# A change to a kernel

A Trainium2 kernel in Tile for eight cores. Each change is traced through the code before it is run; then its result is given, and at the end why.

## The inputs

From the reference program:

~~~python
kernel_name = 'mk_prb_d1_jaxref_r8_00d929'
~~~

The reference program's inputs, by name, type and shape, before any split over the cores:

~~~text
L0_attn_x: bfloat16 [32, 256, 128]
L0_attn_Wq: bfloat16 [128, 128]
L0_attn_bq: bfloat16 [128]
L0_attn_Wk: bfloat16 [128, 128]
L0_attn_bk: bfloat16 [128]
L0_attn_Wv: bfloat16 [128, 128]
L0_attn_bv: bfloat16 [128]
L0_attn_Wm: bfloat16 [128, 128]
L0_attn_bm: bfloat16 [128]
L0_ffn_w_ln1: bfloat16 [128]
L0_ffn_Wq: bfloat16 [128, 1024]
L0_ffn_Wkva: bfloat16 [128, 48]
L0_ffn_Wkvb: bfloat16 [16, 512]
L0_ffn_Wo: bfloat16 [1024, 128]
L0_ffn_w_ln2: bfloat16 [128]
L0_ffn_Wgate: bfloat16 [128, 8]
L0_ffn_expert_bias: bfloat16 [8]
L0_ffn_Wg: bfloat16 [8, 128, 64]
L0_ffn_Wu: bfloat16 [8, 128, 64]
L0_ffn_Wd: bfloat16 [8, 64, 128]
L0_ffn_sWg: bfloat16 [1, 128, 64]
L0_ffn_sWu: bfloat16 [1, 128, 64]
L0_ffn_sWd: bfloat16 [1, 64, 128]
~~~

## The kernel

This version passes the check below. Parts that the changes do not touch are left out, as marked.

~~~python
import numpy as np
from concourse import mybir, bass
from concourse import libnrt
F32 = mybir.dt.float32
BF = mybir.dt.bfloat16
FH = mybir.dt.float16
AL = mybir.AluOpType
AF = mybir.ActivationFunctionType
AX = mybir.AxisListType
PE, ACT, POOL, DVE, SP = (mybir.EngineType.PE, mybir.EngineType.Activation, mybir.EngineType.Pool,
                          mybir.EngineType.DVE, mybir.EngineType.SP)
NB = 4
EPS = 1e-5
ORDER = [(k, b) for b in range(4) for k in "MA"]
def input_shard_spec():
    return {"L0_attn_x": (("core_a", "core_b", "hbm"), None, None)}
def _consts():
    t = np.arange(256.0)
    f = 1.0 / 100000.0 ** (np.arange(0, 32, 2) / 32.0)
    ang = np.outer(np.repeat(f, 2), t)
    c, s = np.cos(ang), np.sin(ang)
    s[0::2] *= -1.0
    ident = np.eye(128)
    tq = np.concatenate([c, s, c, s], 0)
    tk = np.concatenate([np.tile(c, (4, 1)), np.tile(s, (4, 1))], 1)
    p = np.arange(128)
    hm = (p[:, None] // 8 == np.arange(16)[None, :]).astype(float)
    neg = np.where(np.arange(16)[None, None, :] > p[:, None, None], -60000.0, 0.0)
    neg = np.broadcast_to(neg, (128, 16, 16)).reshape(128, 256)
    tri = np.where(p[:, None] > p[None, :], -60000.0, 0.0)
    bd = np.zeros((128, 4, 8))
    for g in range(4):
        for q in range(128):
            bd[q, g, (4 * g + q // 32) % 8] = 1.0
    c0 = np.concatenate([ident, bd.reshape(128, 32)], 1).astype(np.float16)
    c1 = np.concatenate([tk, tq], 1).astype(np.float16)
    c2 = np.concatenate([hm, neg, tri], 1).astype(np.float16)
    return c0, c1, c2
def kernel(tc, ins, outs):
    nc = tc.nc
    I = {k[3:]: v for k, v in ins.items()}
# ... lines 42 to 47 left out
    kd = nc.dram_tensor("kd", [128, 1024], FH)
    md = nc.dram_tensor("md", [NB, 32, 128], FH)
    cd = nc.dram_tensor("cd", [NB, 8, 256], FH)
    from contextlib import ExitStack
    with ExitStack() as st:
# ... lines 53 to 55 left out
        pp = st.enter_context(tc.sbuf_pool(name="pp", bufs=5))
        psS = st.enter_context(tc.psum_pool(name="psS", bufs=2))
        psV = st.enter_context(tc.psum_pool(name="psV", bufs=2))
        psM = st.enter_context(tc.psum_pool(name="psM", bufs=2))
        def misc():
            return psM.tile([128, 512], F32, tag="m", name="m")
        fl = lambda ap: ap.rearrange("p a b -> p (a b)")
        def load(name, shape, ap, eng, dt=BF):
            t = cp.tile(shape, dt, name=name)
            eng.dma_start(out=t[:], in_=ap)
            return t
        x = cp.tile([128, 8, 128], BF, name="x")
# ... lines 68 to 71 left out
        wq = load("wq", [128, 16, 64], I["ffn_Wq"].rearrange("c (h d) -> c h d", h=16), nc.scalar)
        c1 = load("c1", [128, c1_np.shape[1]], c1_d[:, :], nc.scalar, FH)
        wkva = load("wkva", [128, 48], I["ffn_Wkva"][:, :], nc.sync)
        w1 = load("w1", [128, 1], I["ffn_w_ln1"].rearrange("(p o) -> p o", o=1), nc.sync)
        wkvb = load("wkvb", [16, 512], I["ffn_Wkvb"][:, :], nc.sync)
        for b in range(1, NB):
# ... lines 78 to 80 left out
        awv = load("awv", [128, 128], I["attn_Wv"][:, :], nc.sync)
        abq = load("abq", [128, 1], I["attn_bq"].rearrange("(p o) -> p o", o=1), nc.sync)
        abk = load("abk", [128, 1], I["attn_bk"].rearrange("(p o) -> p o", o=1), nc.sync)
        abv = load("abv", [1, 128], I["attn_bv"].rearrange("(o p) -> o p", o=1), nc.sync)
        c2 = load("c2", [128, c2_np.shape[1]], c2_d[:, :], nc.sync, FH)
        wo = cp.tile([128, 4, 128], BF, name="wo")
        for j in range(4):
            nc.sync.dma_start(out=wo[32 * j:32 * j + 32, :, :],
                              in_=I["ffn_Wo"].rearrange("(g j x) c -> j x g c", j=4, x=64)[j, 0:32])
        w2 = load("w2", [128, 1], I["ffn_w_ln2"].rearrange("(p o) -> p o", o=1), nc.sync)
        wgate = load("wgate", [128, 8], I["ffn_Wgate"][:, :], nc.sync)
        ebias = load("ebias", [1, 8], I["ffn_expert_bias"].rearrange("(o p) -> o p", o=1), nc.sync)
        wg = load("wg", [128, 8, 64], I["ffn_Wg"].rearrange("e c i -> c e i"), nc.sync)
        wu = load("wu", [128, 8, 64], I["ffn_Wu"].rearrange("e c i -> c e i"), nc.sync)
        swg = load("swg", [128, 64], I["ffn_sWg"][0], nc.sync)
        swu = load("swu", [128, 64], I["ffn_sWu"][0], nc.sync)
        wd = load("wd", [128, 4, 128], I["ffn_Wd"].rearrange("(r s) i c -> (s i) r c", s=2), nc.sync)
        swd = load("swd", [64, 128], I["ffn_sWd"][0], nc.sync)
        awm = load("awm", [128, 128], I["attn_Wm"][:, :], nc.sync)
        abm = load("abm", [1, 128], I["attn_bm"].rearrange("(o p) -> o p", o=1), nc.sync)
        ident = c0[:, 0:128]
        bd = c0[:, 128:160].rearrange("p (g i) -> p g i", g=4)
        tk = c1[:, 0:512]
        tq = c1[:, 512:768]
        hm = c2[:, 0:16]
        neg = c2[:, 16:272]
        tri = c2[:, 272:400]
        ones1 = cp.tile([1, 128], BF, name="ones1")
        mhalf = cp.tile([128, 16], F32, name="mhalf")
        VL = cp.tile([128, 8, 17], FH, name="VL")
        WLm = cp.tile([128, 4, 2, 4, 16], BF, name="WLm")
        junk = cp.tile([128, 512], BF, name="junk")
        QS = cp.tile([128, 4, 1024], FH, name="QS")
        KS = cp.tile([128, 4, 1024], FH, name="KS")
        V1 = cp.tile([128, 8, 16, 9], FH, name="V1")
        QR = cp.tile([128, 8, 1024], FH, name="QR")
        QL = cp.tile([128, 2, 1024], FH, name="QL")
        KR = cp.tile([128, 1024], FH, name="KR")
        KL = cp.tile([128, 4, 1024], FH, name="KL")
        QP = cp.tile([128, 1024], FH, name="QP")
        KP = cp.tile([128, 1024], FH, name="KP")
        xn = cp.tile([128, 8, 128], FH, name="xn")
        hn = cp.tile([128, 8, 128], FH, name="hn")
        xnT = cp.tile([128, 8, 128], FH, name="xnT")
        hT = cp.tile([128, 8, 128], FH, name="hT")
        zT = cp.tile([128, 8, 128], FH, name="zT")
        x2 = cp.tile([128, 8, 128], F32, name="x2")
        acc = cp.tile([128, 8, 128], FH, name="acc")
        fin = cp.tile([128, 8, 128], BF, name="fin")
        land = cp.tile([128, 8, 8, 128], BF, name="land")
        R = cp.tile([128, 2, 8, 16], F32, name="R")
        w1f = cp.tile([128, 1], F32, name="w1f")
        w2f = cp.tile([128, 1], F32, name="w2f")
        abqf = cp.tile([128, 1], F32, name="abqf")
        abkf = cp.tile([128, 1], F32, name="abkf")
        mvs = cp.tile([128, 8, 2], F32, name="mvs")
        rr_ = cp.tile([128, 8, 2], F32, name="rr_")
# ... lines 138 to 155 stand in the diff
        wqn = cp.tile([128, 16, 32], BF, name="wqn")
        WR = cp.tile([128, 8, 2, 2, 32], BF, name="WR")
        WKa = cp.tile([128, 4, 32], BF, name="WKa")
        WKb = cp.tile([128, 4, 32], BF, name="WKb")
        WQL = cp.tile([128, 2, 2, 64], FH, name="WQL")
# ... lines 161 to 271 stand in the diff
                for s in range(2):
                    rp = slice(64 * s, 64 * s + 64)
                    nc.tensor.matmul(S[:, s, oc], KL[rp, v, kc], QL[rp, i, qc], start=False, stop=False)
            tri_mask(S)
            return S
        def qk_A(b, p):
            S = psS.tile([128, 2, 512], F32, tag="s", name="s")
            g, jj = p // 2, 2 * (p % 2)
            for kb in range(2):
                kc = slice(256 * b + 128 * kb, 256 * b + 128 * kb + 128)
                qc = slice(256 * b + 128 * kb, 256 * b + 256)
                oc = slice(256 * kb, 256 + 128 * kb)
                for s in range(2):
                    rp = slice(32 * (jj + s), 32 * (jj + s) + 9)
# ... lines 286 to 365 stand in the diff
            lgv = mg[:, 0:16].rearrange("p (t e) -> p t e", t=2)
            sel = wk.tile([128, 2, 8], F32, name="sel")
# ... lines 368 to 429 stand in the diff
                for pr in range(4):
                    nc.tensor.matmul(oo, H[:, pr, 128 * t:128 * t + 128], wdf[:, pr, :], start=(pr == 0), stop=False)
                nc.tensor.matmul(oo, H[0:64, 4, 128 * t:128 * t + 128], wdh[:], start=False, stop=False)
# ... lines 433 to 440 stand in the diff
                me = int(arm) % 128
                at = lambda k: libnrt.logical_to_physical_core_id(arm.logical - r + k, arm.node_id_4)
                if r:
                    if b < NB:
                        sl = slice(2 * b, 2 * b + 2)
                        dst = libnrt.PhysicalAddress.from_phys(at(0), node_id=arm.node_id_4)
                        cc.remote_dma(land[:, r, sl, :], fin[:, sl, :], remote_sem=cc.sems[b], pid=dst.pnc, routing_id=dst.rid,
                                      dma_engine_mask=libnrt.get_dma_mask_from_physical(me, at(0)))
                else:
                    if b == 0:
                        cc.wait_entry_barrier(synchronizes=[])
                    if b < NB:
                        nc.sync.dma_start(out=out[b].rearrange("(t p) c -> p t c", p=128), in_=fin[:, 2 * b:2 * b + 2, :])
                    if b > 0:
                        c = b - 1
                        sl = slice(2 * c, 2 * c + 2)
                        n = sum(bin(libnrt.get_dma_mask_from_physical(at(k), me)).count("1") for k in range(1, 8))
                        cc.wait_inc(cc.sems[c], n, acquire=[land[:, 1:8, sl, :]])
                        for t in range(2):
# ... lines 460 to 472 stand in the diff
            nc.gpsimd.memset(WLm[:], 0.0)
# ... lines 474 to 594 stand in the diff
~~~

## The check

Each version is built for the chip and then run in the instruction-level simulator with its race detector on. The run must end, and the outputs must be finite and agree with the reference within bounds. A version can fail by a data race, a semaphore race, a deadlock, NaN or inf, wrong values, a read of memory that it has not written, or a refusal by the build. The simulator fills memory that was never written with NaN and refuses most reads of bytes that still belong to an earlier tile. Tile gives a tile its slot at its first write; tiles of one tag take their slots in the order in which the code first writes them, while other ready work may be reordered; a deadlock over slots is found when the kernel is built. The race detector takes semaphore waits and drains, with what follows from them, as order. Queue order serves between TensorE's matmuls and transposes, except in the row-tile case below; on another engine it does not order a compute instruction's write after an earlier compute instruction's read, whatever the distance. It also counts as data races, when nothing orders them, two engines on one PSUM bank and 32-partition quadrant, reads included; two matmuls from different row tiles of one tiling mode into one bank and quadrant; and two Pool instructions in which different Q7 cores both read or both write the same 16 partitions, the cores being counted from each operand's start partition. A wait on an engine's compute instruction covers its earlier compute instructions. Most reads of SBUF or PSUM bytes last written under another tensor's name are refused, padding included.

## Change 1, to the kernel above

~~~diff
--- before.py
+++ after.py
@@ -138,18 +138,23 @@
         rr0 = cp.tile([128, 8, 2], F32, name="rr0")
         nm = cp.tile([128, 8, 2], F32, name="nm")
         def stats(t0, t1):
+            n = t1 - t0
             for t in range(t0, t1):
+                yield D(.3)
                 bs = wk.tile([128, 6], F32, name="bs")
                 nc.vector.bn_stats(bs[:], x[:, t, :])
                 nc.vector.bn_aggr(mvs[:, t, :], bs[:])
-            n = t1 - t0
+            yield D(.15)
             nc.vector.tensor_scalar(rr0[:, t0:t1, 0], mvs[:, t0:t1, 1], EPS, None, AL.add)
             nc.vector.tensor_scalar(rr0[:, t0:t1, 1], mvs[:, t0:t1, 1], 1.0 + EPS, EPS * EPS, AL.mult, AL.add)
+            yield G(.34 + .32 * n)
             nc.gpsimd.tensor_tensor(rr_[:, t0:t1, :], rr0[:, t0:t1, :], mhalf[:, 0:2 * n].rearrange("p (a b) -> p a b", b=2), AL.pow)
+            yield D(.08)
             nc.vector.scalar_tensor_tensor(nm[:, t0:t1, :], rr_[:, t0:t1, :], -1.0, mvs[:, t0:t1, 0:1].broadcast_to([128, n, 2]), AL.mult, AL.mult)
         def norm(b, eng):
             for dst, i in ((hn, 1), (xn, 0)):
                 for k in (2 * b, 2 * b + 1):
+                    yield D(.23) if eng is nc.vector else G(.43)
                     eng.tensor_scalar(dst[:, k, :], x[:, k, :], rr_[:, k, i:i + 1], nm[:, k, i:i + 1], AL.mult, AL.add)
         identb = cp.tile([128, 128], BF, name="identb")
         wqT = cp.tile([128, 4, 128], BF, name="wqT")
@@ -161,111 +166,140 @@
         BD = cp.tile([128, 4, 8, 16], BF, name="BD")
         WVO = cp.tile([128, 2, 128], FH, name="WVO")
         def xpose(b):
+            yield P(512, 4, alloc=1)
             mt = misc()
             mh = mt[:].bitcast(FH)
             for t in range(2):
                 nc.tensor.transpose(mh[:, 128 * t:128 * t + 128], hn[:, 2 * b + t, :], ident)
+            for t in range(2):
                 nc.tensor.transpose(mh[:, 256 + 128 * t:256 + 128 * t + 128], xn[:, 2 * b + t, :], ident)
             sl = slice(2 * b, 2 * b + 2)
+            yield D(.26, need=[("f0",)])
             nc.vector.tensor_scalar(fl(hT[:, sl, :]), mh[:, 0:256], w1f[:], None, AL.mult)
+            yield D(.2, free=1, post=("xnT", b))
             nc.vector.tensor_copy(fl(xnT[:, sl, :]), mh[:, 256:512])
-        def mla_proj(b):
-            sl = slice(2 * b, 2 * b + 2)
+        def kproj(b):
             tok = slice(256 * b, 256 * b + 256)
-            h = fl(hT[:, sl, :])
+            h = fl(hT[:, 2 * b:2 * b + 2, :])
+            yield P(512, 2, alloc=1)
             mk = misc()
             nc.tensor.matmul(mk[:, 0:256], fl(WKa[:]), h, start=True, stop=True)
             nc.tensor.matmul(mk[:, 256:512], fl(WKb[:]), h, start=True, stop=True)
+            yield D(.6, free=1)
             tmp = wk.tile([128, 2, 256], F32, name="ktmp")
             nc.vector.tensor_tensor(fl(tmp[:]), mk[:], tk, AL.mult)
+            yield G(.68, post=("KR", b)) if b else D(.34, post=("KR", b))
             (nc.gpsimd if b else nc.vector).tensor_tensor(KR[:, tok], tmp[:, 0, :], tmp[:, 1, :], AL.add)
-            yield
-            yield from rope(b, 0)
-            for v in range(2):
-                ml = misc()
-                for u in range(2):
-                    nc.tensor.matmul(ml[:, 256 * u:256 * u + 256], WLm[:, 2 * v + u].rearrange("p a b c -> p (a b c)"), h, start=True, stop=True)
-                nc.scalar.copy(KL[:, 2 * v:2 * v + 2, tok], ml[:].rearrange("p (i t) -> p i t", i=2))
-                yield
+        def rope(b, rr):
+            tok = slice(256 * b, 256 * b + 256)
+            h = fl(hT[:, 2 * b:2 * b + 2, :])
+            yield P(512, 2, alloc=1)
+            mr = misc()
+            for u in range(2):
+                nc.tensor.matmul(mr[:, 256 * u:256 * u + 256], WR[:, 2 * rr + u].rearrange("p a b c -> p (a b c)"), h, start=True, stop=True)
+            yield D(.6, free=1, post=("QR", b, rr))
+            nc.vector.tensor_tensor(QR[:, 2 * rr:2 * rr + 2, tok], mr[:].rearrange("p (i t) -> p i t", i=2),
+                                    tq.unsqueeze(1).broadcast_to([128, 2, 256]), AL.mult)
+        def klproj(b, v):
+            tok = slice(256 * b, 256 * b + 256)
+            h = fl(hT[:, 2 * b:2 * b + 2, :])
+            yield P(512, 2, alloc=1)
+            ml = misc()
+            for u in range(2):
+                nc.tensor.matmul(ml[:, 256 * u:256 * u + 256], WLm[:, 2 * v + u].rearrange("p a b c -> p (a b c)"), h, start=True, stop=True)
+            yield A_(.48, free=1, post=("KL", b, v))
+            nc.scalar.copy(KL[:, 2 * v:2 * v + 2, tok], ml[:].rearrange("p (i t) -> p i t", i=2))
+        def qlproj(b):
+            tok = slice(256 * b, 256 * b + 256)
+            h = fl(hT[:, 2 * b:2 * b + 2, :])
+            yield P(512, 2, alloc=1)
             mq = misc()
             for i in range(2):
                 nc.tensor.matmul(mq[:, 256 * i:256 * i + 256], fl(WQL[:, i]), h, start=True, stop=True)
+            yield A_(.48, free=1, post=("QL", b))
             nc.scalar.copy(QL[:, :, tok], mq[:].rearrange("p (i t) -> p i t", i=2))
-            yield
+        def vlproj(b):
+            sl = slice(2 * b, 2 * b + 2)
+            yield P(32, 2, alloc=1)
             ml = misc()
             for t in range(2):
                 nc.tensor.matmul(ml[:, 16 * t:16 * t + 16], hT[:, 2 * b + t, :], wkva[:, 0:16], start=True, stop=True)
+            yield D(.1, free=1, post=("VL", b))
             nc.vector.tensor_copy(VL[:, sl, 0:16], ml[:, 0:32].rearrange("p (t r) -> p t r", t=2))
-            yield
+        def mla_proj(b):
+            yield from kproj(b)
+            yield from rope(b, 0)
+            yield from klproj(b, 0)
+            yield from qlproj(b)
+            yield from klproj(b, 1)
+            yield from vlproj(b)
             for rr in range(1, 4):
                 yield from rope(b, rr)
-        def rope(b, rr):
-            tok = slice(256 * b, 256 * b + 256)
-            h = fl(hT[:, 2 * b:2 * b + 2, :])
-            mr = misc()
-            for u in range(2):
-                nc.tensor.matmul(mr[:, 256 * u:256 * u + 256], WR[:, 2 * rr + u].rearrange("p a b c -> p (a b c)"), h, start=True, stop=True)
-            nc.vector.tensor_tensor(QR[:, 2 * rr:2 * rr + 2, tok], mr[:].rearrange("p (i t) -> p i t", i=2),
-                                    tq.unsqueeze(1).broadcast_to([128, 2, 256]), AL.mult)
-            yield
-        def proj(b):
-            norm(b, nc.gpsimd)
-            yield
-            xpose(b)
-            yield
-            yield from mla_proj(b)
         def attn1_proj(b):
             sl = slice(2 * b, 2 * b + 2)
             tok = slice(256 * b, 256 * b + 256)
             h = fl(xnT[:, sl, :])
+            yield P(512, 2, alloc=1, need=[("xnT", b)])
             mk = misc()
             nc.tensor.matmul(mk[:, 0:256], awk[:], h, start=True, stop=True)
             nc.tensor.matmul(mk[:, 256:512], awq[:], h, start=True, stop=True)
+            yield A_(.36)
             nc.scalar.activation(KP[:, tok], mk[:, 0:256], AF.Identity, bias=abkf[:])
+            nc.sync.dma_start(out=kd[:, tok], in_=KP[:, tok])
+            yield A_(.36, free=1)
             nc.scalar.activation(QP[:, tok], mk[:, 256:512], AF.Identity, bias=abqf[:])
-            nc.sync.dma_start(out=kd[:, tok], in_=KP[:, tok])
             nc.sync.dma_start(out=qd[:, tok], in_=QP[:, tok])
             for j in range(4):
                 for dst, sr in ((KS, kd), (QS, qd)):
                     nc.sync.dma_start(out=dst[32 * j:32 * j + 8, :, tok], in_=sr[32 * j:32 * j + 32, tok].rearrange("(g d) t -> d g t", g=4))
+            yield G(.57)
             KB = wk.tile([128, 16, 16], FH, name="KB")
             nc.gpsimd.tensor_tensor(KB[:], KP[:, 256 * b:256 * b + 16].unsqueeze(1).broadcast_to([128, 16, 16]),
                                     hm.unsqueeze(2).broadcast_to([128, 16, 16]), AL.mult)
-            yield
-            mv = misc()
-            for t in range(2):
-                nc.tensor.matmul(mv[:, 128 * t:128 * t + 128], xnT[:, 2 * b + t, :], awv[:], start=True, stop=False)
-                nc.tensor.matmul(mv[:, 128 * t:128 * t + 128], ones1[:], abv[:], start=False, stop=True)
-            nc.vector.tensor_copy(V1[:, sl, :, 0:8], mv[:, 0:256].rearrange("p (t h d) -> p t h d", t=2, h=16))
-            yield
+            yield P(768, 3, alloc=1)
             ms = misc()
             kb = fl(KB[:])
             nc.tensor.matmul(ms[:, 0:256], QP[:, 256 * b:256 * b + 128], kb, start=True, stop=False)
             nc.tensor.matmul(ms[:, 0:256], ident, neg, start=False, stop=True)
             nc.tensor.matmul(ms[:, 256:512], QP[:, 256 * b + 128:256 * b + 256], kb, start=True, stop=True)
+            yield D(.6, free=1)
             M = wk.tile([128, 32], F32, name="M")
             nc.vector.tensor_reduce(M[:].rearrange("p (h t) -> p t h", t=2), ms[:].rearrange("p (t h j) -> p t h j", j=16, t=2), AX.X, AL.max)
+            yield D(.1)
             Mn = wk.tile([128, 32], FH, name="Mn")
             nc.vector.tensor_scalar(Mn[:], M[:], -1.0, -40.0 * 8 ** 0.5, AL.mult, AL.add)
-            yield
+            yield P(128, 1, alloc=1)
             mt = misc()
             mh = mt[:].bitcast(FH)
             nc.tensor.transpose(mh[0:32, 0:128], Mn[:], ident)
+            yield D(.15, free=1)
             MT = wk.tile([32, 128], FH, name="MT")
             nc.vector.tensor_copy(MT[:], mh[0:32, 0:128])
             nc.sync.dma_start(out=md[b], in_=MT[:])
             for j in range(4):
                 nc.sync.dma_start(out=QS[32 * j + 8:32 * j + 9, :, tok], in_=md[b].rearrange("(j g t) k -> j g (t k)", t=2, j=4)[j:j + 1])
-            yield
-        PV = {}
+            yield X(6.0, post=("QS", b))
+        def v1proj(b):
+            sl = slice(2 * b, 2 * b + 2)
+            yield P(512, 4, alloc=1, need=[("xnT", b)])
+            mv = misc()
+            for t in range(2):
+                nc.tensor.matmul(mv[:, 128 * t:128 * t + 128], xnT[:, 2 * b + t, :], awv[:], start=True, stop=False)
+                nc.tensor.matmul(mv[:, 128 * t:128 * t + 128], ones1[:], abv[:], start=False, stop=True)
+            yield D(.33, free=1, post=("V1", b))
+            nc.vector.tensor_copy(V1[:, sl, :, 0:8], mv[:, 0:256].rearrange("p (t h d) -> p t h d", t=2, h=16))
+        PVT = {}
+        def tri_mask(S):
+            for s in range(2):
+                ov = S[:, s, :].rearrange("p (a q) -> p a q", q=128)[:, 0:3:2, :]
+                nc.tensor.matmul(ov, ident, tri.unsqueeze(1).broadcast_to([128, 2, 128]), start=False, stop=True)
         def qk_M(b, p):
             S = psS.tile([128, 2, 512], F32, tag="s", name="s")
             i, v = p // 4, p % 4
             for kb in range(2):
                 kc = slice(256 * b + 128 * kb, 256 * b + 128 * kb + 128)
                 qc = slice(256 * b + 128 * kb, 256 * b + 256)
-                w = 256 - 128 * kb
-                oc = slice(256 * kb, 256 * kb + w)
+                oc = slice(256 * kb, 256 + 128 * kb)
                 for s in range(2):
                     rp = slice(64 * s, 64 * s + 64)
                     nc.tensor.matmul(S[:, s, oc], KR[rp, kc], QR[rp, p, qc], start=(kb == 0), stop=False)
@@ -286,80 +320,84 @@
                     nc.tensor.matmul(S[:, s, oc], KS[rp, g, kc], QS[rp, g, qc], start=(kb == 0), stop=False)
             tri_mask(S)
             return S
-        def tri_mask(S):
-            for s in range(2):
-                ov = S[:, s, :].rearrange("p (a q) -> p a q", q=128)[:, 0:3:2, :]
-                nc.tensor.matmul(ov, ident, tri.unsqueeze(1).broadcast_to([128, 2, 128]), start=False, stop=True)
-        def pv(P, s, v0, v1, o0, o1):
-            nc.tensor.matmul(o0, P[:, s, 0:128], v0, start=True, stop=True)
-            nc.tensor.matmul(o1, P[:, s, 128:256], v0, start=True, stop=False)
-            nc.tensor.matmul(o1, P[:, s, 256:384], v1, start=False, stop=True)
-        def emit_pv(kind, b, p, P):
+        def pv(Pt, s, v0, v1, o0, o1):
+            nc.tensor.matmul(o0, Pt[:, s, 0:128], v0, start=True, stop=True)
+            nc.tensor.matmul(o1, Pt[:, s, 128:256], v0, start=True, stop=False)
+            nc.tensor.matmul(o1, Pt[:, s, 256:384], v1, start=False, stop=True)
+        def emit_pv(kind, b, p, Pt):
             if p == 0:
-                PV[kind, b] = [psV.tile([128, 512], F32, tag="v", name="v") for _ in range(2 if kind == "M" else 1)]
-            o = PV[kind, b]
+                PVT[kind, b] = [psV.tile([128, 512], F32, tag="v", name="v") for _ in range(2 if kind == "M" else 1)]
+            o = PVT[kind, b]
             for s in range(2):
                 if kind == "M":
                     h = p + 8 * s
-                    pv(P, s, VL[:, 2 * b, :], VL[:, 2 * b + 1, :], o[0][:, 17 * h:17 * h + 17], o[1][:, 17 * h:17 * h + 17])
+                    pv(Pt, s, VL[:, 2 * b, :], VL[:, 2 * b + 1, :], o[0][:, 17 * h:17 * h + 17], o[1][:, 17 * h:17 * h + 17])
                 else:
                     h = 4 * (2 * (p % 2) + s) + p // 2
                     ov = o[0][:, 0:288].rearrange("p (t h r) -> p t h r", t=2, h=16)
-                    pv(P, s, V1[:, 2 * b, h, :], V1[:, 2 * b + 1, h, :], ov[:, 0, h, :], ov[:, 1, h, :])
+                    pv(Pt, s, V1[:, 2 * b, h, :], V1[:, 2 * b + 1, h, :], ov[:, 0, h, :], ov[:, 1, h, :])
         def mla_fin(b):
-            o = PV[("M", b)]
+            yield X(0, need=[("PV", "M", b)])
+            o = PVT["M", b]
             A = wk.tile([128, 2, 16, 16], FH, name="A")
             for t in range(2):
                 ov = o[t][:, 0:272].rearrange("p (h r) -> p h r", r=17)
                 r = R[:, 0, 2 * b + t, :]
+                yield D(.5, post=("fv", "M", b, t))
                 nc.vector.reciprocal(r, ov[:, :, 16])
                 nc.vector.tensor_tensor(A[:, t], ov[:, :, 0:16], r.unsqueeze(2).broadcast_to([128, 16, 16]), AL.mult)
-            yield
+            yield P(512, 4, alloc=1)
             mt = misc()
             mh = mt[:].bitcast(FH)
             for t in range(2):
                 for kt in range(2):
                     nc.tensor.transpose(mh[:, 256 * t + 128 * kt:256 * t + 128 * kt + 128], fl(A[:, t, 8 * kt:8 * kt + 8, :]), ident)
+            yield D(.33, free=1)
             AT = wk.tile([128, 2, 2, 128], FH, name="AT")
             nc.vector.tensor_copy(AT[:].rearrange("p a b c -> p (a b c)"), mh[:, 0:512])
-            yield
+            yield P(512, 4, alloc=1, need=[("WVO",)])
             my = misc()
             for t in range(2):
                 for kt in range(2):
                     nc.tensor.matmul(my[:, 128 * t:128 * t + 128], AT[:, t, kt, :], WVO[:, kt, :], start=(kt == 0), stop=(kt == 1))
             sl = slice(2 * b, 2 * b + 2)
+            yield D(.34, free=1, post=("x2", b))
             nc.vector.tensor_tensor(x2[:, sl, :], my[:, 0:256].rearrange("p (t c) -> p t c", t=2), xn[:, sl, :], AL.add)
-            yield
         HB = {}
         def moe(b):
             sl = slice(2 * b, 2 * b + 2)
+            yield X(0, need=[("x2", b), ("KS",)])
             mv2 = wk.tile([128, 2, 2], F32, name="mv2")
             for t in range(2):
+                yield D(.3)
                 bs = wk.tile([128, 6], F32, name="bs2")
                 nc.vector.bn_stats(bs[:], x2[:, 2 * b + t, :])
                 nc.vector.bn_aggr(mv2[:, t, :], bs[:])
+            yield D(.25)
             ms = wk.tile([128, 2], F32, name="ms2")
             nc.vector.tensor_tensor(ms[:], mv2[:, :, 0], mv2[:, :, 0], AL.mult)
             nc.vector.scalar_tensor_tensor(ms[:], ms[:], EPS, mv2[:, :, 1], AL.add, AL.add)
+            yield G(.67)
             r2 = wk.tile([128, 2], F32, name="r2")
             nc.gpsimd.tensor_tensor(r2[:], ms[:], mhalf[:, 0:2], AL.pow)
             z = wk.tile([128, 2, 128], FH, name="z")
             for t in range(2):
+                yield G(.35)
                 nc.gpsimd.tensor_scalar(z[:, t, :], x2[:, 2 * b + t, :], r2[:, t:t + 1], 1.0, AL.mult, AL.mult)
-            nc.gpsimd.tensor_tensor(acc[:, sl, :], x2[:, sl, :], x[:, sl, :], AL.add)
-            yield
-            yield
+            yield P(256, 2, alloc=1)
             mt = misc()
             mh = mt[:].bitcast(FH)
             for t in range(2):
                 nc.tensor.transpose(mh[:, 128 * t:128 * t + 128], z[:, t, :], ident)
             zz = fl(zT[:, sl, :])
+            yield D(.26, free=1)
             nc.vector.tensor_scalar(zz, mh[:, 0:256], w2f[:], None, AL.mult)
-            yield
+            yield P(64, 4, alloc=1)
             mg = misc()
             for t in range(2):
                 nc.tensor.matmul(mg[:, 8 * t:8 * t + 8], zT[:, 2 * b + t, :], wgate[:], start=True, stop=False)
                 nc.tensor.matmul(mg[:, 8 * t:8 * t + 8], ones1[:], ebias[:], start=False, stop=True)
+            yield D(.35, free=1)
             m8 = wk.tile([128, 2, 8], F32, name="m8")
             for t in range(2):
                 nc.vector.max(m8[:, t, :], mg[:, 8 * t:8 * t + 8])
@@ -368,62 +406,81 @@
             nc.vector.tensor_tensor(sel[:], lgv, m8[:, :, 1:2].broadcast_to([128, 2, 8]), AL.is_ge)
             lg = wk.tile([128, 2, 8], F32, name="lg")
             nc.vector.tensor_tensor(lg[:], lgv, m8[:, :, 0:1].broadcast_to([128, 2, 8]), AL.subtract)
+            yield A_(.12)
             ex = wk.tile([128, 2, 8], F32, name="ex")
             nc.scalar.activation(ex[:], lg[:], AF.Exp)
-            yield
+            yield D(.6)
             nc.vector.tensor_tensor(ex[:], ex[:], sel[:], AL.mult)
             den = wk.tile([128, 2], F32, name="den")
             nc.vector.tensor_reduce(den[:], ex[:], AX.X, AL.add)
             nc.vector.reciprocal(den[:], den[:])
             cb = wk.tile([128, 2, 8], FH, name="cb")
             nc.vector.tensor_tensor(cb[:], ex[:], den[:].unsqueeze(2).broadcast_to([128, 2, 8]), AL.mult)
-            yield
+            yield P(256, 2, alloc=1)
             mc = misc()
             mch = mc[:].bitcast(FH)
             for t in range(2):
                 nc.tensor.transpose(mch[0:8, 128 * t:128 * t + 128], cb[:, t, :], ident)
+            yield D(.2, free=1, post=("cT", b), plus=5.5)
             cT = wk.tile([8, 256], FH, name="cT")
             nc.vector.tensor_copy(cT[:], mch[0:8, 0:256])
             nc.sync.dma_start(out=cd[b], in_=cT[:])
             CB = wk.tile([128, 4, 256], FH, name="CB")
             for hf in range(2):
                 nc.sync.dma_start(out=CB[64 * hf:64 * hf + 64], in_=cd[b].rearrange("(r s) t -> s r t", s=2)[hf:hf + 1].broadcast_to([64, 4, 256]))
-            yield
             H = hp.tile([128, 5, 256], BF, name="H")
             HB[b] = H
-            for pr in range(5):
+            HB["CB", b] = CB
+            yield X(0, post=("zT", b))
+        def experts(b, prs, last):
+            sl = slice(2 * b, 2 * b + 2)
+            yield X(0, need=[("zT", b)])
+            zz = fl(zT[:, sl, :])
+            H = HB[b]
+            for pr in prs:
                 n = 128 if pr < 4 else 64
+                yield P(512, 2, alloc=1)
                 gu = misc()
                 for k, (wr, ws) in enumerate(((wg, swg), (wu, swu))):
                     w = fl(wr[:, 2 * pr:2 * pr + 2, :]) if pr < 4 else ws[:]
                     nc.tensor.matmul(gu[0:n, 256 * k:256 * k + 256], w, zz, start=True, stop=True)
+                yield A_(.27)
                 th = wk.tile([128, 256], BF, name="th")
                 nc.scalar.activation(th[0:n], gu[0:n, 0:256], AF.Tanh, scale=0.5)
+                yield D(.34)
                 sg = wk.tile([128, 256], BF, name="sg")
                 nc.vector.scalar_tensor_tensor(sg[0:n], th[0:n], 1.0, gu[0:n, 0:256], AL.add, AL.mult)
+                yield D(.34, free=1)
                 nc.vector.tensor_tensor(H[0:n, pr, :], sg[0:n], gu[0:n, 256:512], AL.mult)
-                yield
-            nc.vector.tensor_tensor(H[:, 0:4, :], H[:, 0:4, :], CB[:], AL.mult)
-            yield
+            if not last:
+                yield X(0, post=("ex0", b))
+                return
+            yield D(.6, need=[("cT", b)], post=("H", b))
+            nc.vector.tensor_tensor(H[:, 0:4, :], H[:, 0:4, :], HB["CB", b][:], AL.mult)
+        def accum(b):
+            sl = slice(2 * b, 2 * b + 2)
+            yield G(.65, need=[("x2", b)], post=("acc", b))
+            nc.gpsimd.tensor_tensor(acc[:, sl, :], x2[:, sl, :], x[:, sl, :], AL.add)
         def attn1_fin(b):
             sl = slice(2 * b, 2 * b + 2)
-            ov = PV[("A", b)][0][:, 0:288].rearrange("p (t h r) -> p t h r", t=2, h=16)
+            yield X(0, need=[("PV", "A", b)])
+            ov = PVT["A", b][0][:, 0:288].rearrange("p (t h r) -> p t h r", t=2, h=16)
             r = R[:, 1, sl, :]
+            yield D(.27)
             nc.vector.reciprocal(r, ov[:, :, :, 8])
+            yield D(.34, post=("fv", "A", b, 0))
             A = wk.tile([128, 2, 16, 8], FH, name="A1")
             nc.vector.tensor_tensor(A[:], ov[:, :, :, 0:8], r.unsqueeze(3).broadcast_to([128, 2, 16, 8]), AL.mult)
-            yield
+            yield P(256, 2, alloc=1)
             mt = misc()
             mh = mt[:].bitcast(FH)
             for t in range(2):
                 nc.tensor.transpose(mh[:, 128 * t:128 * t + 128], fl(A[:, t]), ident)
+            yield D(.2, free=1)
             AT = hp.tile([128, 2, 128], FH, name="A1T")
             nc.vector.tensor_copy(fl(AT[:]), mh[:, 0:256])
-            HB["A", b] = AT
-            yield
-        def out_fin(b):
-            sl = slice(2 * b, 2 * b + 2)
-            H, AT = HB[b], HB["A", b]
+            yield P(1800, 16, alloc=1, need=[("H", b), ("acc", b), ("late",)])
+            H = HB[b]
             mo = misc()
             for t in range(2):
                 oo = mo[:, 128 * t:128 * t + 128]
@@ -433,8 +490,8 @@
                 nc.tensor.matmul(oo, ones1[:], abm[:], start=False, stop=False)
                 nc.tensor.matmul(oo, ident, acc[:, 2 * b + t, :], start=False, stop=False)
                 nc.tensor.matmul(oo, AT[:, t, :], awm[:], start=False, stop=True)
+            yield D(.33, free=1, post=("fin", b))
             nc.vector.tensor_copy(fl(fin[:, sl, :]), mo[:, 0:256])
-            yield
         def send(b, cc):
             for arm in tc.SwitchCoreId([POOL, SP], n=128):
                 r = arm.logical % 8
@@ -460,13 +517,199 @@
                             nc.sync.dma_start(out=out.rearrange("(r b) (t p) c -> b t p r c", r=8, p=128)[c, t, :, 1:8], in_=land[:, 1:8, 2 * c + t, :])
         wdf = cp.tile([128, 4, 128], BF, name="wdf")
         wdh = cp.tile([64, 128], BF, name="wdh")
-        def late_weights():
-            nc.gpsimd.tensor_scalar(wdf[:], wd[:], 0.5, 1.0, AL.mult, AL.mult)
-            nc.gpsimd.tensor_scalar(wdh[:], swd[:], 0.5, 1.0, AL.mult, AL.mult)
         def warm(n):
             d = psV.tile([128, 512], F32, tag="v", name="v")
             for _ in range(n):
                 nc.tensor.matmul(d[:], junk[:, 0:128], junk[:], start=True, stop=True)
+        def fold0():
+            yield X(3.2)
+            src = wkva[:, 16:48]
+            sw = wkva[:, 16:48].rearrange("p (i two) -> p i two", two=2)
+            yield D(.4)
+            nc.vector.tensor_copy(w1f[:], w1[:])
+            nc.vector.tensor_copy(WKa[:], src.unsqueeze(1).broadcast_to([128, 4, 32]))
+            wkb2 = WKb[:].rearrange("p r (i two) -> p r i two", two=2)
+            for k in range(2):
+                nc.vector.tensor_copy(wkb2[:, :, :, k], sw[:, :, 1 - k].unsqueeze(1).broadcast_to([128, 4, 16]))
+            yield X(0, post=("f0",))
+        def fold_lm():
+            yield X(3.2)
+            yield G(.6, post=("WLm",))
+            for v in range(4):
+                nc.gpsimd.tensor_copy(WLm[:, v, :, v, :], wkva[:, 0:16].unsqueeze(1).broadcast_to([128, 2, 16]))
+        def fold_r():
+            yield X(2.8)
+            for s in range(2):
+                qsrc = wq[:, 8 * s:8 * s + 8, 32:64]
+                q2 = qsrc.rearrange("p h (i two) -> p h i two", two=2)
+                db = WR[:, :, s, 1, :].rearrange("p h (i two) -> p h i two", two=2)
+                yield A_(.3)
+                nc.scalar.copy(WR[:, :, s, 0, :], qsrc)
+                for k in range(2):
+                    yield G(.25)
+                    nc.gpsimd.tensor_copy(db[:, :, :, k], q2[:, :, :, 1 - k])
+            yield X(0, post=("WR",))
+        def fold_ql():
+            yield X(2.8)
+            yield A_(.1)
+            nc.scalar.copy(identb[:], ident)
+            yield A_(.5)
+            nc.scalar.copy(wqn[:], wq[:, :, 0:32])
+            yield P(600, 8, alloc=1)
+            mt = misc()
+            mtb = mt[:].bitcast(BF)
+            for g in range(4):
+                nc.tensor.transpose(mtb[:, 512 + 16 * g:512 + 16 * g + 16], wkvb[:, 128 * g:128 * g + 128], identb[0:16, 0:16])
+            for g in range(4):
+                nc.tensor.transpose(mtb[:, 128 * g:128 * g + 128], fl(wqn[:, 4 * g:4 * g + 4, :]), identb[:])
+            yield A_(.48)
+            nc.scalar.copy(fl(wqT[:]), mtb[:, 0:512])
+            yield D(.6, free=1)
+            nc.vector.tensor_tensor(BD[:], mtb[:, 512:576].rearrange("p (g r) -> p g r", g=4).unsqueeze(2).broadcast_to([128, 4, 8, 16]),
+                                    bd.unsqueeze(3).broadcast_to([128, 4, 8, 16]), AL.mult)
+            yield P(256, 4, alloc=1)
+            ml = misc()
+            for g in range(4):
+                i0 = (4 * g) % 8
+                nc.tensor.matmul(ml[:, 64 * g:64 * g + 64], wqT[:, g, :], fl(BD[:, g, i0:i0 + 4, :]), start=True, stop=True)
+            yield D(.33, free=1, post=("WQL",))
+            nc.vector.tensor_copy(WQL[:].rearrange("p i s c -> p s i c"), ml[:, 0:256].rearrange("p (s i c) -> p s i c", s=2, i=2))
+        def fold_late():
+            yield X(6.0)
+            yield G(1.7)
+            nc.gpsimd.memset(KS[:].bitcast(F32), float(np.frombuffer(np.uint32(0x3C003C00).tobytes(), np.float32)[0]))
+            yield G(.2)
+            nc.gpsimd.memset(V1[:, :, :, 8:9], 1.0)
+            yield D(.3)
+            nc.vector.tensor_copy(abqf[:], abq[:])
+            nc.vector.tensor_copy(abkf[:], abk[:])
+            nc.vector.tensor_copy(w2f[:], w2[:])
+            yield X(0, post=("KS",))
+            yield X(6.0)
+            yield P(512, 4, alloc=1, need=[("WQL",)])
+            mv = misc()
+            for kt in range(2):
+                for gg in range(2):
+                    g = 2 * kt + gg
+                    nc.tensor.matmul(mv[:, 128 * kt:128 * kt + 128], fl(BD[:, g]), wo[:, g, :], start=(gg == 0), stop=(gg == 1))
+            yield D(.33, free=1, post=("WVO",))
+            nc.vector.tensor_copy(fl(WVO[:]), mv[:, 0:256])
+            yield G(.6)
+            nc.gpsimd.tensor_scalar(wdf[:], wd[:], 0.5, 1.0, AL.mult, AL.mult)
+            yield G(.26)
+            nc.gpsimd.tensor_scalar(wdh[:], swd[:], 0.5, 1.0, AL.mult, AL.mult)
+            yield X(0, post=("late",))
+        def chain(*gens):
+            for g in gens:
+                yield from g
+        def wait(*names):
+            yield X(0, need=list(names))
+        def delay_until(step):
+            yield X(0, need=[("step", step)])
+        steps = [(k, b, p) for k, b in ORDER for p in range(8)]
+        NS = len(steps)
+        start = {(k, b): 8 * i for i, (k, b) in enumerate(ORDER)}
+        Sb, Pb = {}, {}
+        qk = {"M": qk_M, "A": qk_A}
+        def qk_chain():
+            for s, (k, b, p) in enumerate(steps):
+                need = [("E", s - 2)] if s >= 2 else []
+                if k == "M":
+                    need += [("QR", b, p // 2), ("KL", b, p % 4 // 2), ("QL", b), ("KR", b)]
+                else:
+                    need += [("QS", b)]
+                yield P((768 if k == "M" else 384) + 512, 6, need=need, post=("S", s))
+                Sb[s] = qk[k](b, p)
+        def exp_chain():
+            for s, (k, b, p) in enumerate(steps):
+                yield A_(.69, need=[("S", s)] + ([("pv", s - 5)] if s >= 5 else []), post=[("E", s), ("step", s)])
+                Pt = pp.tile([128, 2, 384], BF, tag="P", name="P")
+                nc.scalar.activation(Pt[:], Sb.pop(s)[:, :, 0:384], AF.Exp, scale=0.125 if k == "M" else 8 ** -0.5)
+                Pb[s] = Pt
+        def pv_chain():
+            prevs = {}
+            for s, (k, b, p) in enumerate(steps):
+                need = [("E", s)]
+                if p == 0:
+                    need += [("VL", b) if k == "M" else ("V1", b)]
+                    if k == "M" and b > 0:
+                        need += [("fv", "M", b - 1, 0), ("fv", "M", b - 1, 1), ("fv", "A", b - 1, 0)]
+                    elif k == "A":
+                        need += [("fv", "M", b, 0), ("fv", "M", b, 1)]
+                yield P(100, 6, need=need, post=[("pv", s)] + ([("PV", k, b)] if p == 7 else []))
+                emit_pv(k, b, p, Pb.pop(s))
+        def out_chain(cc):
+            for b in range(NB):
+                yield X(0, need=[("fin", b)])
+                send(b, cc)
+                yield X(3.0)
+            send(NB, cc)
+        class Op:
+            def __init__(self, eng, dur, alloc=0, free=0, need=(), post=None, plus=0.0):
+                self.eng, self.dur, self.alloc, self.free, self.need = eng, dur, alloc, free, list(need)
+                self.post = post if isinstance(post, list) else [post] if post else []
+                self.plus = plus
+        def D(d, **k):
+            return Op("D", d, **k)
+        def G(d, **k):
+            return Op("G", d, **k)
+        def A_(d, **k):
+            return Op("A", d, **k)
+        def X(d, **k):
+            return Op("X", d, **k)
+        def P(cols, n, **k):
+            return Op("P", cols / 1950.0 + .012 * n, **k)
+        SEM = 0.2
+        def run(chains):
+            clk = dict(P=0.0, A=0.0, D=0.0, G=0.0)
+            ev = {}
+            rel = [0.0, 0.0]
+            live = []
+            for i, (pri, g) in enumerate(chains):
+                op = next(g, None)
+                if op is not None:
+                    live.append(dict(pri=pri, g=g, op=op, t=0.0, eng="X", own=[], i=i))
+            nalloc = 0
+            rels = {-1: 0.0, -2: 0.0}
+            while live:
+                best = None
+                for c in live:
+                    op = c["op"]
+                    if any(n not in ev for n in op.need):
+                        continue
+                    t = c["t"] + (SEM if c["eng"] != op.eng and op.eng != "X" else 0.0)
+                    for n in op.need:
+                        t = max(t, ev[n] + SEM)
+                    if op.alloc:
+                        if nalloc - NMISC not in rels:
+                            continue
+                        t = max(t, rels[nalloc - NMISC] + SEM)
+                    ready = t
+                    if op.eng != "X":
+                        t = max(t, clk[op.eng])
+                    key = (t + (0 if op.eng == "X" else c["pri"]), ready, c["i"])
+                    if best is None or key < best[0]:
+                        best = (key, c, t)
+                if best is None:
+                    raise RuntimeError("stuck: " + str([(c["op"].eng, c["op"].need, c["op"].alloc) for c in live]))
+                _, c, t = best
+                op = c["op"]
+                if op.alloc:
+                    c["own"].append(nalloc)
+                    nalloc += 1
+                end = t + op.dur
+                if op.eng != "X":
+                    clk[op.eng] = end
+                if op.free:
+                    rels[c["own"].pop(0)] = end
+                for n in op.post:
+                    ev[n] = end + op.plus
+                c["t"], c["eng"] = end, op.eng
+                c["op"] = next(c["g"], None)
+                if c["op"] is None:
+                    live.remove(c)
+            return clk, ev
+        NMISC = 2
         with tc.manual_schedule(engines={PE, ACT, DVE, POOL}):
             nc.vector.memset(junk[:], 0.0)
             nc.gpsimd.memset(mhalf[:], -0.5)
@@ -474,121 +717,19 @@
             nc.gpsimd.memset(VL[:, :, 16:17], 1.0)
             nc.gpsimd.memset(ones1[:], 1.0)
             warm(9)
-            stats(0, 2)
-            nc.vector.tensor_copy(w1f[:], w1[:])
-            nc.scalar.copy(identb[:], ident)
-            nc.scalar.copy(wqn[:], wq[:, :, 0:32])
-            src = wkva[:, 16:48]
-            sw = wkva[:, 16:48].rearrange("p (i two) -> p i two", two=2)
-            nc.vector.tensor_copy(WKa[:], src.unsqueeze(1).broadcast_to([128, 4, 32]))
-            wkb2 = WKb[:].rearrange("p r (i two) -> p r i two", two=2)
-            for k in range(2):
-                nc.vector.tensor_copy(wkb2[:, :, :, k], sw[:, :, 1 - k].unsqueeze(1).broadcast_to([128, 4, 16]))
-            for s in range(2):
-                qsrc = wq[:, 8 * s:8 * s + 8, 32:64]
-                q2 = qsrc.rearrange("p h (i two) -> p h i two", two=2)
-                db = WR[:, :, s, 1, :].rearrange("p h (i two) -> p h i two", two=2)
-                nc.scalar.copy(WR[:, :, s, 0, :], qsrc)
-                for k in range(2):
-                    nc.gpsimd.tensor_copy(db[:, :, :, k], q2[:, :, :, 1 - k])
-            for v in range(4):
-                nc.gpsimd.tensor_copy(WLm[:, v, :, v, :], wkva[:, 0:16].unsqueeze(1).broadcast_to([128, 2, 16]))
-            norm(0, nc.vector)
-            mt = misc()
-            mtb = mt[:].bitcast(BF)
-            for g in range(4):
-                nc.tensor.transpose(mtb[:, 512 + 16 * g:512 + 16 * g + 16], wkvb[:, 128 * g:128 * g + 128], identb[0:16, 0:16])
-            for g in range(4):
-                nc.tensor.transpose(mtb[:, 128 * g:128 * g + 128], fl(wqn[:, 4 * g:4 * g + 4, :]), identb[:])
-            warm(3)
-            xpose(0)
-            nc.scalar.copy(fl(wqT[:]), mtb[:, 0:512])
-            warm(2)
-            mp = mla_proj(0)
-            next(mp)
-            nc.vector.tensor_tensor(BD[:], mtb[:, 512:576].rearrange("p (g r) -> p g r", g=4).unsqueeze(2).broadcast_to([128, 4, 8, 16]),
-                                    bd.unsqueeze(3).broadcast_to([128, 4, 8, 16]), AL.mult)
-            ml = misc()
-            for g in range(4):
-                i0 = (4 * g) % 8
-                nc.tensor.matmul(ml[:, 64 * g:64 * g + 64], wqT[:, g, :], fl(BD[:, g, i0:i0 + 4, :]), start=True, stop=True)
-            nc.vector.tensor_copy(WQL[:].rearrange("p i s c -> p s i c"), ml[:, 0:256].rearrange("p (s i c) -> p s i c", s=2, i=2))
-            warm(2)
-            for _ in range(5):
-                next(mp)
-            nc.gpsimd.memset(KS[:].bitcast(F32), float(np.frombuffer(np.uint32(0x3C003C00).tobytes(), np.float32)[0]))
-            nc.gpsimd.memset(V1[:, :, :, 8:9], 1.0)
-            def rest():
-                yield from mp
-                nc.vector.tensor_copy(abqf[:], abq[:])
-                nc.vector.tensor_copy(abkf[:], abk[:])
-                yield
-                yield from attn1_proj(0)
-                mv = misc()
-                for kt in range(2):
-                    for gg in range(2):
-                        g = 2 * kt + gg
-                        nc.tensor.matmul(mv[:, 128 * kt:128 * kt + 128], fl(BD[:, g]), wo[:, g, :], start=(gg == 0), stop=(gg == 1))
-                nc.vector.tensor_copy(fl(WVO[:]), mv[:, 0:256])
-                nc.vector.tensor_copy(w2f[:], w2[:])
-                yield
-            def stat(b):
-                stats(2 * b, 2 * b + 2)
-                yield
-                yield
             with tc.collective(replica_groups=[list(range(8))], shared_outs=[land[:]], sems=NB) as cc:
-                steps = [(k, b, p) for k, b in ORDER for p in range(8)]
-                NS = len(steps)
-                start = {(k, b): 8 * i for i, (k, b) in enumerate(ORDER)}
-                LAG = 2
-                lanes = [
-                    [(0, rest())] + [g for b in range(1, NB) for g in ((16 * b - 14, stat(b)), (16 * b - 14, proj(b)), (16 * b - 13, attn1_proj(b)))],
-                    [(start["M", b] + 7 + LAG, mla_fin(b)) for b in range(NB)],
-                    [(start["M", b] + 7 + LAG + 3, moe(b)) for b in range(NB)],
-                    [(start["A", b] + 7 + LAG, attn1_fin(b)) for b in range(NB)],
-                ]
-                outs_at = {}
-                S, P = {}, {}
-                done_moe, done_fin = set(), set()
-                def advance(lane, s, n):
-                    L = lanes[lane]
-                    while n and L and L[0][0] <= s:
-                        try:
-                            next(L[0][1])
-                            n -= 1
-                        except StopIteration:
-                            L.pop(0)
-                            if lane == 2:
-                                done_moe.add(NB - 1 - len(L))
-                            if lane == 3:
-                                done_fin.add(NB - 1 - len(L))
-                sent = set()
-                def flush():
-                    for b in range(NB):
-                        if b in done_moe and b in done_fin and b not in sent:
-                            for _ in out_fin(b):
-                                pass
-                            send(b, cc)
-                            sent.add(b)
-                qk = {"M": qk_M, "A": qk_A}
-                S[0] = qk[steps[0][0]](*steps[0][1:])
-                s = 0
-                while s < NS or len(sent) < NB:
-                    if s < NS:
-                        k, b, p = steps[s]
-                        Pt = pp.tile([128, 2, 384], BF, tag="P", name="P")
-                        nc.scalar.activation(Pt[:], S.pop(s)[:, :, 0:384], AF.Exp, scale=0.125 if k == "M" else 8 ** -0.5)
-                        P[s] = Pt
-                    if s + 1 < NS:
-                        S[s + 1] = qk[steps[s + 1][0]](*steps[s + 1][1:])
-                    if 0 <= s - LAG < NS:
-                        emit_pv(*steps[s - LAG], P.pop(s - LAG))
-                    advance(1, s, 1)
-                    advance(3, s, 1)
-                    advance(0, s, 2 if s < 8 else 1)
-                    advance(2, s, 1)
-                    flush()
-                    if s == 1:
-                        late_weights()
-                    s += 1
-                send(NB, cc)
+                L = [(-1.0, qk_chain()), (-.6, exp_chain()), (-.5, pv_chain())]
+                L += [(-.4, mla_fin(b)) for b in range(NB)] + [(-.4, attn1_fin(b)) for b in range(NB)]
+                L += [(-.3, fold0()), (-.3, fold_lm()), (-.3, fold_ql()), (-.3, fold_r()), (0, fold_late())]
+                L += [(-.3, chain(stats(0, 2), norm(0, nc.vector), xpose(0), kproj(0), wait(("WR",)), rope(0, 0), rope(0, 1), vlproj(0), rope(0, 2), rope(0, 3)))]
+                L += [(-.3, chain(wait(("WQL",), ("KR", 0)), qlproj(0))), (-.3, chain(wait(("WLm",), ("KR", 0)), klproj(0, 0), klproj(0, 1)))]
+                for b in range(1, NB):
+                    L += [(0, chain(delay_until(16 * b - 15), stats(2 * b, 2 * b + 2), norm(b, nc.gpsimd), xpose(b), mla_proj(b)))]
+                for b in range(NB):
+                    L += [(-.1, chain(wait(("KS",)), attn1_proj(b))), (0, v1proj(b))]
+                    L += [(0, moe(b)), (0, accum(b)), (0, chain(experts(b, [0, 1, 2, 3, 4], True)))]
+                L += [(0, out_chain(cc))]
+                clk, ev = run(L)
+                print("STEPS", [round(ev[("E", s)], 1) for s in range(NS)])
+                print("EV", sorted((round(v, 1), k) for k, v in ev.items() if k[0] not in ("E", "S", "step", "pv")))
+                print("model", clk, max(ev[("fin", b)] for b in range(NB)))
~~~

### Trace

1. The hunks, in order.
- Hunk 1: `stats` and `norm` become generators that yield costs; `mvs`, `rr0`, `rr_`, `nm` keep their indices.
- Hunk 2: `xpose`, `kproj`, `rope`, `klproj`, `qlproj`, `vlproj`, `attn1_proj`, `v1proj` are split, each taking `misc()` tiles (psM, tag "m", 2 slots). `tri_mask` moves up.
- Hunk 3: `PVT` replaces `PV` (psV, 2 slots); `mla_fin` and `moe` yield costs.
- Hunk 4: `experts` and `accum` are split out; `attn1_fin` absorbs `out_fin`; `H` and `A1T` stay in `hp`.
- Hunk 5: the last copy into `fin` posts `("fin", b)`.
- Hunk 6: `late_weights` goes; the `fold_*` generators, the four main chains and the simulator `run` are added.
- Hunk 7: the straight-line body becomes `run(L)`; the later `warm` calls go.

2. How does `run` relate events to emission? It picks an op, sets `ev[n] = end + op.plus`, then calls `next(c["g"], None)`, which emits the instructions after that yield. Post and emission share one iteration, so whoever sees an event is emitted later. The exceptions would be posts whose work spans further yields. `("WR",)`, `("KS",)`, `("late",)`, `("zT", b)` and `("QS", b)` are each posted by a trailing `X`, after their work. `("WLm",)` sits on the single G whose loop follows. The order of emission is therefore sound.

3. Names. `D`, `G`, `A_`, `X`, `P`, `NMISC` are closures bound before `run(L)` runs any generator. The old local `P` in `pv` is now `Pt`; `mla_fin`'s local `A` does not collide with `A_`. `yield D(.23) if eng is nc.vector else G(.43)` parses as a yield of the conditional. The final `sorted` compares tuples whose equal heads have like types. Nothing raises.

4. Does psM deadlock? Allocation n requires n-2 in `rels`; it starts with `{-1, -2}`. Trips: n=0 and n=1 pass at once, n=2 needs 0 freed. Pairing: `xpose` alloc, D, D free; `fold_ql` alloc, A, D free, alloc, D free; `attn1_proj` three allocs (mk freed after the QP activation, ms after the reduce, mt after MT); `moe` three; `experts` one per pr, freed after the multiply by `gu[0:n, 256:512]`; `attn1_fin` two. The freeing op is always the last reader, and `moe`'s `lg` read of `mg` precedes the next yield. Between an alloc and its free the only `need` is `xpose`'s `("f0",)`, which `fold0` posts without an alloc. `attn1_fin` takes `mo` only once H, acc and late exist. No cycle here.

5. psS and pp. `qk_chain` at s needs `("E", s-2)`, so two S tiles live at most. For s=0,1 there is no need; s=63 needs E 61. `exp_chain` at s≥5 needs `("pv", s-5)`; pp has 5 slots. Both match.

6. psV. `warm(9)` takes one tile with no reader. M0 takes two; A0 needs `("fv","M",0,0)` and `(...,1)`, each posted with the multiply that last reads o[t]. M1 needs both fv M 0 and `("fv","A",0,0)`, the post on `A1`'s multiply, after the reciprocal. Hence both slots have had their final read emitted. Does M1's wait block something it depends on? `attn1_fin(0)` needs `("PV","A",0)`, at s=15, and pv order is s order. Closed.

7. Can `run` get stuck? Chain b≥1 waits for step 16b-15 (1, 17, 33). Steps up to 16b-1 need nothing of block b. M_b needs QR, KL, QL, KR of b, all posted by `mla_proj(b)`; A_b needs QS(b), from `attn1_proj(b)`, which needs xnT(b) and KS. For b=0, `qlproj` waits on WQL and `klproj` on WLm, both with KR 0. Every name needed has a poster.

8. Can ACT priority starve others for ever? exp has -.6 and may win each gap, but when s=8 needs QS(0) or s=16 needs KL(1), exp is no candidate and the remaining ACT ops go by start time plus priority, then by ready time. Delay, no block.

9. Is anything read before it is written? First block: `w1f`, `WKa`, `WKb` come in `fold0`, before `("f0",)`, needed by `xpose`'s D, before `kproj`. WR precedes `rope`, and `wait(("WR",))` covers it. `WLm[:]` is memset before `run`. `abqf`, `abkf`, `w2f` and the KS memset precede `("KS",)`, awaited by `attn1_proj` and `moe`. `v1proj` does not wait for KS, yet reads nothing of it; V1's column 8 memset precedes KS, hence QS(0), hence the first A qk and its pv. BD and WQL precede `WVO` through `("WQL",)`; WVO precedes `my`. `wdf` and `wdh` precede `mo` by late. VL(b) and V1(b) are needed at p=0. All closed by emission order, and Tile adds the semaphores.

10. Do interleaved chains overrun the `wk` or `hp` tags? Their `bufs` are in left-out lines. Under manual order a third live tile of one tag can deadlock with two slots. `attn1_proj(0)` and `attn1_proj(1)` can overlap, since block 1 starts at step 1: KB, M, Mn, MT then have two live. `attn1_proj(2)` starts after step 17, which follows QS(0). `H(0)` and `H(1)` may overlap; H(2) needs x2(2), after step 39, and fin(0) is ready well earlier in the model. Two live at most is expected; one slot could be fatal, which the printed lines do not show.

11. PSUM groups. Each accumulation group's matmuls stand between two yields, as in `my`, `mo`, `mv`, so chains never split a group. In `pv`, o1's start and its add are adjacent. Since the Trainium skill's PSUM page says a start clears the written bits of the whole bank over its quadrants, this matters: no foreign start falls inside a group in one bank. The row tiles of `qk_M` and `qk_A` still put s=0 and s=1 in separate banks.

12. Engines. G ops touch only SBUF (`accum`, `z`, `KB`, WLm, wdf); DVE and ACT read PSUM, with one PSUM input each. No new tile grows SBUF.

13. Collective. `send(b)` follows `("fin", b)` after the copy into `fin` is emitted; blocks go 0..3, then `send(NB, cc)`. Rank 0's `wait_inc` for c=b-1 depends on peers' earlier sends, which wait for nothing of rank 0 beyond the entry barrier. Semaphore use per block is unaltered.

14. Weighing: no certain fault appears. The riskiest part is the overlap of `wk` and `hp` tiles under a fixed order, a deadlock if it bites; the step gates `16 * b - 15` keep it to about two. Misc slots are closed by `nalloc - NMISC not in rels`. A pass is forecast.

Verdict before the run: it passes the check (chance of passing: 77 in 100).

### Result

The version passed the check.

## Why change 1 passed

A near version deadlocked:

~~~text
concourse.bass_interp.DeadlockException: Deadlock detected!
Tile P_731 (needed by I-732, InstActivation from kernel.py::627) is waiting for a slot of tag 'P' (without tag= or offset=, a tile's tag is its name) of pool 'pp' (bufs=5); all of that tag's slots are held by P_686, P_695, P_704, P_713, P_722.
Tile s_733 (needed by I-734, InstMatmult from kernel.py::320) is waiting for a slot of tag 's' (without tag= or offset=, a tile's tag is its name) of pool 'psS' (bufs=2); all of that tag's slots are held by s_715, s_724.
If the tiles on a line above must be live at the same time, raise bufs= for their tag or give some of them another tag.
[cut]
~~~

From that version to this one:

~~~diff
--- before.py
+++ after.py
@@ -623,5 +623,5 @@
         def exp_chain():
             for s, (k, b, p) in enumerate(steps):
-                yield A_(.69, need=[("S", s)], post=[("E", s), ("step", s)])
+                yield A_(.69, need=[("S", s)] + ([("pv", s - 5)] if s >= 5 else []), post=[("E", s), ("step", s)])
                 Pt = pp.tile([128, 2, 384], BF, tag="P", name="P")
                 nc.scalar.activation(Pt[:], Sb.pop(s)[:, :, 0:384], AF.Exp, scale=0.125 if k == "M" else 8 ** -0.5)
@@ -637,5 +637,5 @@
                     elif k == "A":
                         need += [("fv", "M", b, 0), ("fv", "M", b, 1)]
-                yield P(100, 6, need=need, post=("PV", k, b) if p == 7 else None)
+                yield P(100, 6, need=need, post=[("pv", s)] + ([("PV", k, b)] if p == 7 else []))
                 emit_pv(k, b, p, Pb.pop(s))
         def out_chain(cc):
@@ -731,3 +731,5 @@
                 L += [(0, out_chain(cc))]
                 clk, ev = run(L)
+                print("STEPS", [round(ev[("E", s)], 1) for s in range(NS)])
+                print("EV", sorted((round(v, 1), k) for k, v in ev.items() if k[0] not in ("E", "S", "step", "pv")))
                 print("model", clk, max(ev[("fin", b)] for b in range(NB)))
~~~

The easiest place to break was the `P` tag of `pp`, which has `bufs=5`. `exp_chain` first writes a new `P` tile at each step, and only the matmuls of `emit_pv` for an older step let a slot go. The engines are manually scheduled, so the order in which `run` resumes the generators is the program order. The model in `run` accounts for `misc()` slots but knows nothing of `pp`, so only a listed `need` can hold `exp_chain` back.

The passing line is `need=[("S", s)] + ([("pv", s - 5)] if s >= 5 else [])`, with `pv_chain` posting `[("pv", s)]`. The sixth `P` tile is then emitted only after the matmuls that read the first.

The near version lacked both. At `k == "A"`, p=0, or at a later M block, `pv_chain` also waits for `("fv", ...)`, while `exp_chain` could run on. Its message shows that `exp_chain` ran on: `P_731` waits while five `P` tiles hold the slots, and `s_733` waits behind two held `s` tiles. From `P_686` to `P_731` the names step by nine, which is one `s` tile, the six matmuls of `qk_A` with `tri_mask`, one `P` tile and its activation, so no matmul of `emit_pv` was emitted between them. The matmuls that would free the oldest `P` therefore stood later on TensorE, behind the matmul waiting for `s_733`, whose slot needs the blocked activation. The rule, a slot returns only after its tile's last access, comes from the message and the code.

The trace in hindsight. The forecast was right. Step 5 decided it, by matching `("pv", s-5)` against the five slots of `pp`, though it did not follow what happens without that need.

Step 4 holds: by the printed yields the only `need` between an alloc and its free is `xpose`'s, and its "`moe` three" recounts correctly as `mt`, `mg`, `mc`. Step 13's "Rank 0's `wait_inc`" holds no engine: it only declares a count, and later accesses of `land` wait.

Step 10 rested on left-out `bufs` lines and on a guess of two live tiles; the pass settles that doubt for this build. The pass settles nothing about the chip.

To carry over. When generators driven by a build-time cost model fix the order of manually scheduled engines, check for each pool tag with limited `bufs` whose writer can run ahead of its readers that something holds the writer back until the last reader of the tile whose slot is reused is emitted: an explicit need, as for `P`, slot accounting in the model, as for `misc()`, or the order within one chain.
